# A change to a kernel

A Trainium2 kernel in raw Bass. Each change is traced through the code before it is run; then its result is given, and at the end why.

## The inputs

From the reference program:

~~~python
kernel_name = 'mk_macaron_d2_jaxref_r8_4740b2'
~~~

The reference program's inputs, by name, type and shape:

~~~text
L0_attn_x: float32 [1, 2048, 128]
L0_attn_time_decay: float32 [1, 1, 128]
L0_attn_time_first: float32 [1, 1, 128]
L0_attn_time_mix_k: float32 [1, 1, 128]
L0_attn_time_mix_v: float32 [1, 1, 128]
L0_attn_time_mix_r: float32 [1, 1, 128]
L0_attn_Wk: float32 [128, 128]
L0_attn_Wv: float32 [128, 128]
L0_attn_Wr: float32 [128, 128]
L0_attn_Wo: float32 [128, 128]
L0_ffn_router_w: float32 [128, 8]
L0_ffn_router_b: float32 [8]
L0_ffn_w1: float32 [8, 128, 512]
L0_ffn_b1: float32 [8, 512]
L0_ffn_w2: float32 [8, 512, 128]
L0_ffn_b2: float32 [8, 128]
L1_attn_gamma: float32 [128]
L1_attn_w_qkv: float32 [128, 3072]
L1_attn_w_out: float32 [1024, 128]
L1_ffn_w_gate: int32 [384, 128]
L1_ffn_w_up: int32 [384, 128]
L1_ffn_w_down: int32 [128, 384]
~~~

## The kernel

This version passes the check below. Parts that the changes do not touch are left out, as marked.

~~~python
import concourse.bass as bass
from concourse import mybir
from concourse.alu_op_type import AluOpType as ALU
from contextlib import ExitStack
fp32 = mybir.dt.float32
fp32r = mybir.dt.float32r
int32 = mybir.dt.int32
ACT = mybir.ActivationFunctionType
AX = mybir.AxisListType
ds = bass.ds
C = 128
T = 2048
CH = 512
NC = T // CH
NT = T // 128
TPC = CH // 128
E, H0 = 8, 512
HT0 = H0 // 128
UNITS = E * HT0
HEADS, DH = 16, 64
PAIRS = HEADS // 2
H1 = 384
HT1 = H1 // 128
GROUPS = NT // 2
LN_EPS = 1e-5
RMS_EPS = 1e-12
QUANT_SCALE = 1.0 / 127.0
SCORE_SCALE = DH ** -0.5
NO_STATE = -1e38
EXCLUDE = -3.0e38
LAG = 4
PV_LAG = 3
PRIME = 1
# ... lines 34 to 39 stand in the diff
PART = NT // 2
FIRST_MAXIMA = 2 * PART
V_STEPS = NT // TPC
V_SPLIT = ((0, 3), (1, 6))
SCALE_GROUP = 3
COPY_GROUP = 2
ACC = GROUPS // 2
PIECES = 4
PIECE = CH // PIECES
MOVES_HI, MOVES_LO = 4, 2
SPARE = ((((5, "sums", 0), (7, "out", 0)),
          ((4, "sums", 0), (5, "turn", 1), (6, "v", 0), (7, "out", 0)),
          ((3, "v", 1), (5, "sums", 0), (6, "turn", 0), (7, "out", 0)),
          ((3, "qk", 0), (4, "sums", 0), (5, "qk", 1), (6, "out", 0), (7, "qk", 2))),
         (((3, "v", 2), (5, "sums", 0), (7, "out", 0)),
          ((3, "v", 3), (4, "sums", 0), (5, "turn", 1), (7, "out", 0)),
          ((5, "sums", 0), (6, "turn", 0), (7, "out", 0)),
          ((3, "qk", 0), (4, "sums", 0), (5, "qk", 1), (6, "out", 0), (7, "qk", 2))))
LOW_QK = {(3, 4): 0, (3, 6): 1}
LATE_LOW = {0: 2, 2: 3}
LATE_QK = 1
LAST_ADD = 7
REST_END, NEXT_END = (0, 6), (2, 6)
OPENING_TURN = 18
LATE_OUT, END_SUMS, END_OUT = 6, 4, 5
VAR_BANK, SPREAD_BANK, DOWN_BANK = (4, 5, 4, 5), (6, 7, 6, 7), ((7, 7, 7, 7), (6, 7, 7, 7))
ATT_BANK, OPEN_BANK, LATE_BANK = (6, 0, 1, 2), (3, 0, 1, 2), 6
TICKS = 2 * NC * UNITS
TAIL = LAG + 6
HEAD_START = 18
NORMS = ((0, 0), (0, 1), (0, 2), (1, 0), (0, 3), (1, 1), (2, 0), (1, 2), (2, 1), (1, 3), (2, 2), (2, 3),
         (3, 0), (3, 1), (3, 2))
ROUTE_AT = (-18, 2, 25, 62, 99, 136, 173, 202)
FFN_NORM_AT = (222, 235, 248)
RWKV_AT = (40, 77, 114, 151)
WEIGHTS_AT = (-6, -2, 2, 6, 10, 14, 18, 22)
MOST = 112
WEIGHT_PARTS = ((0, 1), (1, 2), (2, 4), (4, 8))
N_MEAN, N_CEN, N_SQR, N_VAR, N_STD, N_REC, N_SPREAD, N_OUT = 0, 1, 2, 5, 6, 7, 10, 11
R_HIGH, R_LOGITS, R_LOW, R_TOP, R_SECOND, R_EXP, R_GATES = 12, 14, 13, 15, 16, 17, 18
R_TURN = (22, 25, 22, 22, 22, 22, 21, 21)
K_DIFF, K_MIX, K_PROJECT, K_EVICT = 12, (13, 14, 15), (15, 16, 18), (16, 17, 19)
K_MAX, K_F1, K_F2, K_Q, K_E1, K_E2 = 17, 18, 19, 20, 21, 22
K_EXP = (20, 21, 22, 23)
K_FV, K_EV, K_SCAN_B, K_DEN, K_DEN2, K_SCAN_A = 22, 24, 24, 26, 27, 29
K_LN, K_INV, K_EA, K_NUM, K_GATE, K_NR, K_NR2, K_OUT, K_PROJECT_OUT, K_ADD = 29, 30, 31, 32, 33, 34, 35, 39, 46, 47
DEQUANT_AT = (226, 230)
W_BASE, W_HI, W_LO, W2_HI, W2_LO = 0, 1, 1, 2, 3
def macaron_kernel(nc, a, out, g_scratch, l_scratch, r_scratch):
    ctx = ExitStack()
    with ctx:
        def sb(name, shape, dt=fp32, where=ctx):
            return where.enter_context(nc.sbuf_tensor(name, shape, dt))
        def sem(name):
            return ctx.enter_context(nc.semaphore(name))
        x = sb("x", [C, T])
        xn = sb("xn", [C, T])[:, :]
        x_h = sb("x_h", [C, T], fp32r)
        x_l = sb("x_l", [C, T], fp32r)
        ident = sb("ident", [128, 128])
        inv_c = sb("inv_c", [128, 128])
        ln_s = sb("ln_s", [128, NT])
        eps = sb("eps", [128, 1])
        ln_r = sb("ln_r", [128, NT])
        ln_n = sb("ln_n", [128, NT])
        gamma1 = sb("gamma1", [C, 1])
        wgu = sb("wgu", [C, 2, H1], fp32r)
        wd = sb("wd", [128, HT1, C], fp32r)
        one = ExitStack()
        w1_h = sb("w1_h", [C, E, H0], fp32r, one)
        w1_l = sb("w1_l", [C, E, H0], fp32r, one)
        w2_h = sb("w2_h", [128, E, HT0, C], fp32r, one)
# ... lines 112 to 188 left out
        ps = ctx.enter_context(nc.psum_tensor("ps", [128, 8, CH], fp32))
# ... lines 190 to 200 left out
        act_step, pool_step = sem("act_step"), sem("pool_step")
        wkv_prod, wkv_den, wkv_inv = sem("wkv_prod"), sem("wkv_den"), sem("wkv_inv")
        wkv_a, wkv_num, rwkv_added = sem("wkv_a"), sem("wkv_num"), sem("rwkv_added")
        w1_ready, w2_hi, w2_lo, rt_read = sem("w1_ready"), sem("w2_hi"), sem("w2_lo"), sem("rt_read")
        ln_mean, ln_cen, ln_sq, ln_var = sem("ln_mean"), sem("ln_cen"), sem("ln_sq"), sem("ln_var")
        ln_std, ln_rec, ln_bc, ln_out = sem("ln_std"), sem("ln_rec"), sem("ln_bc"), sem("ln_out")
        xh_done, xl_done = sem("xh_done"), sem("xl_done")
        w_hi, w_lo = sem("w_hi"), sem("w_lo")
        rt_logits, rt_diff, rt_exp, rt_gates = sem("rt_logits"), sem("rt_diff"), sem("rt_exp"), sem("rt_gates")
        gt_ps, gt_done, g_stored = sem("gt_ps"), sem("gt_done"), sem("g_stored")
        g_loaded = [sem(f"g_loaded{e}") for e in range(E)]
        h_ps, h_hi, h_done = sem("h_ps"), sem("h_hi"), sem("h_done")
        w2_done, y_gate, y_add = sem("w2_done"), sem("y_gate"), sem("y_add")
        mixed, kvr_ps, kvr_done, wkv_arg, wkv_exp = sem("mixed"), sem("kvr_ps"), sem("kvr_done"), sem("wkv_arg"), sem("wkv_exp")
        wkv_out, o_ps = sem("wkv_out"), sem("o_ps")
        f_ps, f_sigmoid, f_silu, f_prod, f_hi, f_lo, f_down = (
            sem("f_ps"), sem("f_sigmoid"), sem("f_silu"), sem("f_prod"), sem("f_hi"), sem("f_lo"), sem("f_down"))
        rms_std = sem("rms_std")
        qk_loaded = sem("qk_loaded")
        wv_loaded, wo_loaded = sem("wv_loaded"), sem("wo_loaded")
        qkw_hi, qkw_lo, vw_hi, vw_lo = sem("qkw_hi"), sem("qkw_lo"), sem("vw_hi"), sem("vw_lo")
        v_ps, v_out, v_hi, v_lo = sem("v_ps"), sem("v_out"), sem("v_hi"), sem("v_lo")
        proj_ps, hi_done, lo_done = sem("proj_ps"), sem("hi_done"), sem("lo_done")
        hi_moved = [sem("hi_moved0"), sem("hi_moved1")]
        first_moved, rest_moved = [sem(f"first_moved{n}") for n in range(NC)], sem("rest_moved")
        lo_moved = [[sem(f"lo_moved{i}{j}") for j in range(2)] for i in range(2)]
        m_ready, mt_ps, mt_done, m_loaded = sem("m_ready"), sem("mt_ps"), sem("mt_done"), sem("m_loaded")
        st_ps, raw_done, ph_done, pl_done, pv_done = (
            sem("st_ps"), sem("raw_done"), sem("ph_done"), sem("pl_done"), sem("pv_done"))
        s_ps, s_max = sem("s_ps"), sem("s_max")
        half_sum, all_sum, l_ps, l_done, o_done = (
            sem("half_sum"), sem("all_sum"), sem("l_ps"), sem("l_done"), sem("o_done"))
        l_stored, l_loaded = sem("l_stored"), sem("l_loaded")
        r_ready, r_stored, r_loaded, o_scaled = sem("r_ready"), sem("r_stored"), sem("r_loaded"), sem("o_scaled")
        out_ps, out_add = sem("out_ps"), sem("out_add")
        end_l, end_r, end_o = sem("end_l"), sem("end_r"), sem("end_o")
        stored = sem("stored")
        block = ctx.enter_context(nc.Block())
        def chunk(c):
            return ds(c * CH, CH)
        def sums_bank(c):
            return 6 + c % 2
        def spare_bank(c):
            return 6 + (c + 1) % 2
        def chunk_of(head, c):
            return NC * head + c
        def before(head, c, by):
            c -= by
            while c < 0:
                head, c = head - 1, c + NC
            return head, c
        def exists(head):
            return not isinstance(head, int) or head >= 0
        def wait_hi_moved(eng, head, par, n):
            eng.wait_ge(hi_moved[par], 16 * MOVES_HI * (2 * (head - (2 if par == 0 else par)) + n + 1))
        def wait_lo_moved(eng, head, par, n):
            eng.wait_ge(lo_moved[par][n % 2], 16 * MOVES_LO * (head - (2 if par == 0 else par) + n // 2 + 1))
        def wait_first_moved(eng, n):
            eng.wait_ge(first_moved[n], 16 * 4)
        def slots(g):
            return p_raw[:, g if g < ACC else g + 1, :, :].rearrange("p n b -> p b n")
        def spare_plan(head, c, par, project, has_next):
            plan = []
            for at, kind, n in SPARE[par][c]:
                if kind in ("v", "qk") and not project:
                    continue
                if kind == "turn" and n == 0 and not has_next:
                    continue
                if kind == "sums" and not exists(before(head, c, 1)[0]):
                    continue
                if kind == "out" and not exists(before(head, c, 2)[0]):
                    continue
# ... lines 273 to 278 stand in the diff
                return [(head, AHEAD + rest + i) for i in range(REST_OF_MAXIMA[c][g])]
            return [(head + 1, ahead + i) for i in range(NEXT_MAXIMA[c][g])] if has_next else []
        def wait_x(eng, k, c):
            if k == 0:
                eng.wait_ge(x_loaded[c], 16)
            elif k == 2:
                eng.wait_ge(rwkv_added, c + 1)
            elif k == 1 or k == 3:
                eng.wait_ge(y_add, E * ((k // 2) * NC + c + 1))
            elif k == 5:
                eng.wait_ge(out_add, NC * (HEADS - 1) + c + 1)
            else:
                eng.wait_ge(x_ready, PRIME + c + 1)
        def norm_index(k, c):
            return NORMS.index((k, c))
        def varied(t):
            return sum(b + N_VAR < t for b in ROUTE_AT + RWKV_AT + FFN_NORM_AT)
        def turned(t):
            return sum(b + turn < t for b, turn in zip(ROUTE_AT, R_TURN))
        def read(t):
            return sum(b + R_LOGITS < t for b in ROUTE_AT)
        def added(t):
            return sum(b + K_PROJECT_OUT < t for b in RWKV_AT)
        def earlier_norms(i, rwkv):
            return sum(k in ((1,) if rwkv else (0, 2)) for k, _ in NORMS[:i])
        CONST = 3 + E + 2
        L1_CONST = 3
        @block.sync
        def _(sp):
            def load_x(c):
                sp.dma_start(x[:, chunk(c)], a["xT"][:, chunk(c)]).then_inc(x_loaded[c], 16)
            def load_weights(i):
                lo, hi = WEIGHT_PARTS[i]
                for rows in (slice(0, MOST), slice(MOST, C - 1)):
                    sp.dma_start(w1_raw[rows, lo:hi, :], a["w1T"][rows, lo:hi, :]).then_inc(w1_loaded[i], 16)
                sp.dma_start(w1_base[:, lo:hi, :],
                             a["w1T"][C - 1:C, lo:hi, :].to_broadcast([C, hi - lo, H0])).then_inc(w1_loaded[i], 16)
            def load_second_weights(i):
                lo, hi = WEIGHT_PARTS[i]
                sp.dma_start(w2_raw[:, lo:hi, :, :], a["w2T"][:, lo:hi, :, :]).then_inc(w2_loaded[i], 16)
            load_x(0)
            load_weights(0)
            sp.dma_start(b1[:, :], a["b1T"].rearrange("p e a -> p (e a)")).then_inc(b1_loaded, 16)
            sp.dma_start(rw[:, :], a["router_w"]).then_inc(small_loaded, 16)
            sp.dma_start(rb[:, :], a["router_b"].rearrange("(a e) -> a e", a=1).to_broadcast([128, E])).then_inc(small_loaded, 16)
            sp.dma_start(b2[:, :], a["b2T"]).then_inc(small_loaded, 16)
            sp.wait_ge(const_row, 1)
            sp.dma_start(x_h[C - 1:C, :].bitcast(fp32), h_l[0:1, :, :].rearrange("p a n -> p (a n)").bitcast(fp32)).then_inc(row_loaded, 16)
            load_second_weights(0)
            load_weights(1)
            sp.wait_ge(b1_done, 1)
            sp.dma_start(w1_raw[C - 1:C, :, :].rearrange("p e n -> p (e n)"), b1_row[:, :]).then_inc(b1_moved, 16)
            load_second_weights(1)
            load_x(1)
            load_weights(2)
            load_second_weights(2)
            for c in range(2, NC):
                load_x(c)
            load_weights(3)
            load_second_weights(3)
            sp.dma_start(rwkv_w[:, :, :], a["rwkv_wT"]).then_inc(rwkv_loaded, 16)
            sp.dma_start(mix[:, :], a["mix"]).then_inc(rwkv_loaded, 16)
            sp.dma_start(gamma1[:, :], a["gamma"]).then_inc(l1_loaded, 16)
            for j in range(2 * NC):
                if j == 2 * NC - 1:
                    sp.wait_ge(rwkv_added, NC)
                    sp.dma_start(wgu_i, a["w_gate_upT"]).then_inc(l1_loaded, 16)
                    sp.dma_start(wd_i, a["w_downT"]).then_inc(l1_loaded, 16)
                sp.wait_ge(gt_done, j + 1)
                rows = g_scratch[j // NC, :, chunk(j % NC)]
                sp.dma_start(rows, g_t[:, :]).then_inc(g_stored, 16)
                sp.wait_ge(g_stored, 16 * (j + 1))
# ... lines 351 to 465 left out
            for c in range(NC):
                sp.wait_ge(x_ready, PRIME + NC + c + 1)
# ... lines 468 to 470 left out
        def _(pool):
# ... lines 472 to 484 left out
            def low_weights(t):
                for e, base in enumerate(WEIGHTS_AT):
# ... lines 487 to 493 left out
            def low_x(t):
                for j, base in enumerate(ROUTE_AT):
# ... lines 496 to 500 left out
                for c, base in enumerate(FFN_NORM_AT):
# ... lines 502 to 509 left out
            def rwkv(t):
                for c, base in enumerate(RWKV_AT):
# ... lines 512 to 548 left out
            def low_product(k, c):
                at = k * NC + c
                for ht in range(HT1):
                    pool.wait_ge(f_hi, at * HT1 + ht + 1)
                    pool.wait_ge(f_down, PRIME + at)
# ... lines 554 to 633 left out
        def _(pe):
# ... lines 635 to 679 left out
            def route(t):
                for j, base in enumerate(ROUTE_AT):
# ... lines 682 to 697 left out
                for c, base in enumerate(FFN_NORM_AT):
                    norm(3, c, t - base, t)
            def rwkv(t):
                for c, base in enumerate(RWKV_AT):
# ... lines 702 to 752 left out
            def gate_and_up(k, c, tiles=range(HT1)):
                pe.wait_ge(xl_done, NC * (2 * k + 2) + c + 1)
                for ht in tiles:
                    pe.wait_ge(f_prod, PRIME + max((k * NC + c - 1) * HT1 + ht + 1, 0))
# ... lines 757 to 766 left out
            def down(k, c):
# ... lines 768 to 771 left out
                else:
                    pe.wait_ge(x_ready, PRIME + NC * k + c)
# ... lines 774 to 779 left out
            def first_ffn():
# ... lines 781 to 789 left out
                gate_and_up(0, 2, (1, 2))
                down(0, 1)
                gate_and_up(0, 3)
                pe.wait_ge(ln_out, NC * 3 + NC)
                mean(4, 0, ATT_BANK[0])
                down(0, 2)
                variances(4, 0, ATT_BANK[0])
                pe.wait_ge(f_prod, PRIME + HT1 * (NC - 1) + 1)
                mean(4, 1, ATT_BANK[1])
                spread(4, 0, ATT_BANK[0])
                down(0, 3)
            def last_ffn():
                for c in range(NC):
                    mean(5, c, c)
                variances(5, 0, VAR_BANK[0])
                variances(5, 1, VAR_BANK[1])
                spread(5, 0, SPREAD_BANK[0])
                pe.wait_ge(ln_std, NC * 5 + 1)
                variances(5, 2, VAR_BANK[2])
                pe.wait_ge(ln_std, NC * 5 + 2)
                variances(5, 3, VAR_BANK[3])
                spread(5, 1, SPREAD_BANK[1])
                gate_and_up(1, 0)
                pe.wait_ge(ln_out, NC * 5 + 1)
                spread(5, 2, SPREAD_BANK[2])
                gate_and_up(1, 1)
                pe.wait_ge(ln_out, NC * 5 + 2)
                spread(5, 3, SPREAD_BANK[3])
                down(1, 0)
                gate_and_up(1, 2)
                down(1, 1)
                gate_and_up(1, 3)
                down(1, 2)
                down(1, 3)
            def norm_and_project():
                variances(4, 1, ATT_BANK[1])
                mean(4, 2, ATT_BANK[2])
                spread(4, 1, ATT_BANK[1])
                pe.wait_ge(f_prod, PRIME + HT1 * (NC - 1) + 2)
                mean(4, 3, ATT_BANK[3])
                variances(4, 2, ATT_BANK[2])
                pe.wait_ge(l1_const, L1_CONST)
                pe.wait_ge(qkw_lo, 1)
                first_projection(0)
                spread(4, 2, ATT_BANK[2])
                variances(4, 3, ATT_BANK[3])
                first_projection(1)
                spread(4, 3, ATT_BANK[3])
                first_projection(2)
                first_projection(3)
            def first_projection(n):
                pe.wait_ge(xl_done, NC * 3 + n + 1)
                project_qk(0, n, OPEN_BANK[n])
            def project_qk(par, c, bank):
                w_hi_ = qk_h[par][:, :, :].rearrange("p a d -> p (a d)")
                w_lo_ = qk_l[par][:, :, :].rearrange("p a d -> p (a d)")
                split_product(ps[:, bank, :], w_hi_, w_lo_, x_h[:, chunk(c)], x_l[:, chunk(c)], True, True).then_inc(proj_ps, 1)
            def project_v(b, bank):
                for t in range(TPC):
                    tile = slice((TPC * b + t) * 128, (TPC * b + t) * 128 + 128)
                    o = ps[:, bank, t * 128:t * 128 + 128]
                    mm(o, x_h[:, tile], wv_hl[:, 1, :], start=True, stop=False)
                    mm(o, x_h[:, tile], wv_hl[:, 0, :], start=False, stop=False)
                    last = mm(o, x_l[:, tile], wv_hl[:, 0, :], start=False, stop=True)
                last.then_inc(v_ps, 1)
            def score_pair(head, par, q, first_bank=4):
                it, half = PAIR_AT[q]
                if q == PAIR_AT.index((0, half)) and head == 0:
                    for n in (2 * half, 2 * half + 1):
                        wait_first_moved(pe, n)
                elif q == PAIR_AT.index((0, half)):
# ... lines 861 to 867 stand in the diff
                              start=True, stop=True)
                last.then_inc(s_ps, 1)
            def turn_maxima(head, par, part, bank):
                tiles = ds(part * PART, PART)
                pe.wait_ge(m_ready, 2 * head + part + 1)
                mm(ps[0:PART, bank, 0:128], m_col[par][:, tiles], ident[:, :],
                   start=True, stop=True).then_inc(mt_ps, 1)
            def scores_t(head, par, c, g):
                n = GROUPS * chunk_of(head, c) + g
                if g == 0 and c % 2 == 0:
                    pe.wait_ge(m_loaded, 16 * (2 * head + c // 2 + 1))
                if not (isinstance(n, int) and n < 2):
                    pe.wait_ge(raw_done, n - 1)
                    pe.wait_ge(ph_done, n - 1)
                for j in range(2):
                    jt = 2 * g + j
                    st = ps[:, 2 * (g % 2) + j, :]
                    mm(st, ka[par][:, jt * 128:jt * 128 + 128], qa[par][:, ds(c * CH, CH)], start=True, stop=False)
                    last = mm(st, kb[par][:, jt * 128:jt * 128 + 128], qb[par][:, ds(c * CH, CH)], start=False, stop=True)
                last.then_inc(st_ps, 1)
            def values(head, par, c, g):
                n = GROUPS * chunk_of(head, c) + g
                if c == 0 and g == 0:
                    pe.wait_ge(v_lo, head + 1)
                pe.wait_ge(ph_done, n + 1)
                pe.wait_ge(pl_done, n + 1)
                bank = sums_bank(c)
                def high(j, start, stop):
                    return mm(ps[:, bank, :], v_hl[:, par, 2 * g + j, :], p_h[:, g % 4, j, :], start=start, stop=stop)
                def low(j):
                    return mm(ps[0:DH, bank, :], v_hl[:, par, 2 * g + j, 0:DH], p_l[:, g % 4, j, :], start=False, stop=False)
                high(0, g == 0, False)
                low(0)
                low(1)
                high(1, False, g == GROUPS - 1).then_inc(pv_done, 1)
            def column_sums(head, c, bank):
                pe.wait_ge(all_sum, PIECES * (chunk_of(head, c) + 1))
                mm(ps[0:1, bank, :], inv_c[:, 0:1], l_sum[:, :], start=True, stop=True).then_inc(l_ps, 1)
            def project_out(head, par, c, bank):
                k = chunk_of(head, c)
                if c == 0:
                    pe.wait_ge(wo_loaded, 32 * (head + 1))
                pe.wait_ge(o_scaled, k + 1)
                mm(ps[:, bank, :], w_o[par][:, :], o_raw[:, c % 2, :], start=True, stop=True).then_inc(out_ps, 1)
            def evicted(head, pair, c, kind, n):
                k = chunk_of(head, c)
                if kind == "turn":
                    pe.wait_ge(mt_done, 2 * (head + 1 - n) + n + 1)
                elif kind == "sums":
                    pe.wait_ge(l_done, k)
                elif kind == "out":
                    pe.wait_ge(out_add, k - 1)
                elif kind == "v":
                    pe.wait_ge(v_out, V_STEPS * (pair + 1) + n + 1)
                elif kind == "qk":
                    pe.wait_ge(hi_done, NC * (head + 2) + n + 1)
                    pe.wait_ge(lo_done, NC * (head + 2) + n + 1)
            def main_chunk(pair, par, c, has_next, project, late_project):
                head = 2 * pair + par
                last = isinstance(head, int) and head == HEADS - 1
                plan = spare_plan(head, c, par, project, has_next)
                for g in range(GROUPS):
                    scores_t(head, par, c, g)
                    pairs = maxima_plan(head, c, g, has_next)
                    for of, q in pairs[:1]:
                        score_pair(of, of % 2, q)
                    if g == PV_LAG:
                        if c > 0:
                            then = (head, pair, c - 1)
                            previous = spare_plan(head, c - 1, par, project, has_next)
                        else:
                            then = (head - 1, pair + par - 1, NC - 1)
                            previous = spare_plan(head - 1, NC - 1, 1 - par, late_project, True) if exists(head - 1) else []
                            if late_project:
                                previous.append((0, "qk", 3))
                        for _, kind, n in previous[-1:]:
                            evicted(*then, kind, n)
                    if g >= PV_LAG:
                        values(head, par, c, g - PV_LAG)
                    elif exists(before(head, c, 1)[0]):
# ... lines 948 to 954 stand in the diff
                        project_qk(1 - par, NC - 1, spare)
                    spare = spare_bank(c)
                    for i, (at, kind, n) in enumerate(plan):
                        if at != g:
                            continue
                        if i == 0:
                            if exists(before(head, c, 1)[0]):
                                pe.wait_ge(o_done, chunk_of(head, c))
                        else:
                            evicted(head, pair, c, plan[i - 1][1], plan[i - 1][2])
                        scaled, summed = before(head, c, 2), before(head, c, 1)
                        if kind == "turn":
                            turn_maxima(head + 1 - n, par if n == 1 else 1 - par, n, spare)
                        elif kind == "sums":
                            column_sums(*summed, spare)
                        elif kind == "out":
                            project_out(scaled[0], par if c >= 2 else 1 - par, scaled[1], spare)
                        elif kind == "v":
                            if n == 0:
                                pe.wait_ge(vw_lo, pair + 2)
                            project_v(n, spare)
                        elif kind == "qk":
                            if n == 0:
                                pe.wait_ge(qkw_lo, head + 3)
                            project_qk(par, n, spare)
            def end_sums(head, c, bank):
                pe.wait_ge(all_sum, PIECES * (chunk_of(head, c) + 1))
                mm(ps[:, bank, :], inv_c[:, :], l_sum[:, :], start=True, stop=True).then_inc(end_l, 1)
            def end_out(bank):
                pe.wait_ge(end_o, 1)
                mm(ps[:, bank, :], w_o[(HEADS - 1) % 2][:, :], o_raw[:, (NC - 1) % 2, :], start=True, stop=True).then_inc(out_ps, 1)
            def window(pair, par, has_next, project, late_project):
# ... lines 987 to 993 stand in the diff
                        turn_maxima(0, 0, 0, 0)
                    if 1 <= q <= NC:
                        n = q - 1
                        if n == 0:
                            pe.wait_ge(qkw_lo, 2)
                        pe.wait_ge(lo_done, n + 1)
                        pe.wait_ge(hi_done, n + 1)
                        project_qk(1, n, OPEN_BANK[n])
                    elif NC < q <= 2 * NC:
                        b = q - NC - 1
                        if b == 0:
                            pe.wait_ge(vw_lo, 1)
                        pe.wait_ge(lo_done, NC + b + 1)
# ... lines 1007 to 1013 stand in the diff
                window(0, 1, True, True, True)
                for pair in range(1, PAIRS - 1):
                    window(pair, 0, True, True, True)
                    window(pair, 1, True, True, True)
                window(PAIRS - 1, 0, True, False, True)
                window(PAIRS - 1, 1, False, False, False)
                for g in range(GROUPS - PV_LAG, GROUPS):
                    values(HEADS - 1, 1, NC - 1, g)
                end_sums(HEADS - 1, NC - 1, END_SUMS)
                pe.wait_ge(out_add, NC * HEADS - 2)
                project_out(HEADS - 1, 1, NC - 2, LATE_OUT)
                end_out(END_OUT)
            mixtures()
            first_ffn()
            norm_and_project()
            attention()
            last_ffn()
        @block.scalar
        def _(act):
            af = nc.scalar.activation
            def square(k, c):
                act.wait_ge(ln_cen, NC * k + c + 1)
                af(late_sqr[:, chunk(c)], late_cen[:, chunk(c)], ACT.Square).then_inc(ln_sq, 1)
            def deviation(k, c, bank):
                act.wait_ge(ln_var, NC * k + c + 1)
                af(ln_s[:, TPC * c:TPC * c + TPC], ps[:, bank, 0:TPC], ACT.Sqrt, bias=eps[:, 0:1]).then_inc(ln_std, 1)
                if k == 4:
                    af(ln_n[:, TPC * c:TPC * c + TPC], ps[:, bank, 0:TPC], ACT.Sqrt, scale=float(C)).then_inc(rms_std, 1)
            def high_part(j, c):
                act.wait_ge(ln_out, NC * (0, 2, 3, 4, 5)[j] + c + 1)
                af(x_h[:, chunk(c)], xn[:, chunk(c)], ACT.Copy).then_inc(xh_done, 1)
            def high_weights(t):
                for e, base in enumerate(WEIGHTS_AT):
                    if t - base == W_HI:
                        act.wait_ge(w1_ready, e + 1)
                        act.wait_ge(b1_moved, 16)
                        af(w1_h[:, e, :], w1_raw[:, e, :], ACT.Copy).then_inc(w_hi, 1)
                    if t - base == W2_HI:
                        act.wait_ge(w2_loaded[[e < hi for _, hi in WEIGHT_PARTS].index(True)], 16)
                        af(w2_h[:, e, :, :].rearrange("p a n -> p (a n)"), w2_raw[:, e, :, :].rearrange("p a n -> p (a n)"),
                           ACT.Copy).then_inc(w2_hi, 1)
            def norm(k, c, at):
                i = norm_index(k, c)
                if at == N_SQR:
                    act.wait_ge(ln_cen, i + 1)
                    af(sqr[:, :], cen[:, :], ACT.Square).then_inc(ln_sq, 1)
                elif at == N_STD:
                    act.wait_ge(ln_var, i + 1)
                    af(ln_s[:, 0:TPC], ps[:, 7, 0:TPC], ACT.Sqrt, bias=eps[:, 0:1]).then_inc(ln_std, 1)
            def route(t):
                for j, base in enumerate(ROUTE_AT):
                    at, k, c = t - base, 2 * (j // NC), j % NC
                    norm(k, c, at)
                    if at == R_HIGH:
                        act.wait_ge(ln_out, norm_index(k, c) + 1)
                        af(x_h[0:C - 1, chunk(c)], xn[0:C - 1, chunk(c)], ACT.Copy).then_inc(xh_done, 1)
                    elif at == R_EXP:
                        act.wait_ge(rt_diff, j + 1)
                        af(rt[:, 3, :], rt[:, 2, :], ACT.Exp).then_inc(rt_exp, 1)
                    elif at == R_TURN[j] + 1:
                        act.wait_ge(gt_ps, j + 1)
                        if j > 0:
                            act.wait_ge(g_stored, 16 * j)
                        af(g_t[:, :], ps[0:E, 7, :], ACT.Copy, scale=0.5).then_inc(gt_done, 1)
                for c, base in enumerate(FFN_NORM_AT):
                    norm(3, c, t - base)
                    if t - base == R_HIGH:
                        high_part(2, c)
            def rwkv(t):
                for c, base in enumerate(RWKV_AT):
                    at = t - base
# ... lines 1085 to 1122 left out
            def high_products(k, c):
                at = k * NC + c
                for ht in range(HT1):
                    act.wait_ge(f_prod, PRIME + at * HT1 + ht + 1)
                    act.wait_ge(f_down, PRIME + at)
# ... lines 1128 to 1235 left out
            def main_chunk(pair, par, c, has_next, project, late_project):
                head = 2 * pair + par
                last = isinstance(head, int) and head == HEADS - 1
                plan = spare_plan(head, c, par, project, has_next)
# ... lines 1240 to 1259 left out
            def window(pair, par, has_next, project, late_project):
                main_chunk(pair, par, 0, has_next, project, late_project)
# ... lines 1262 to 1265 left out
                for c in range(1, NC):
                    main_chunk(pair, par, c, has_next, project, late_project)
# ... lines 1268 to 1294 left out
        def _(dve):
# ... lines 1296 to 1298 left out
            for primed in (x_ready, s_max, f_prod, f_down):
                nc.vector.sem_inc(primed, PRIME)
# ... lines 1301 to 1331 left out
            def base_weights(t):
                for e, base in enumerate(WEIGHTS_AT):
# ... lines 1334 to 1358 left out
            def route(t):
                for j, base in enumerate(ROUTE_AT):
# ... lines 1361 to 1381 left out
                for c, base in enumerate(FFN_NORM_AT):
# ... lines 1383 to 1393 left out
            def rwkv(t):
                for c, base in enumerate(RWKV_AT):
# ... lines 1396 to 1476 left out
            def add_down(k, c):
                dve.wait_ge(f_down, PRIME + k * NC + c + 1)
# ... lines 1479 to 1538 left out
                        wait_lo_moved(dve, head, par, n - 2)
                    else:
                        wait_lo_moved(dve, head - 1, 1 - par, NC - 2 + n)
                stt(lo.bitcast(fp32r), ps[:, bank, :], qk_scale[:, 0:1], hi, ALU.mult, ALU.subtract).then_inc(lo_done, 1)
            def first_half_sum(head, c, i):
                k = chunk_of(head, c)
                cols = slice(i * PIECE, i * PIECE + PIECE)
                if i == 0:
                    dve.wait_ge(raw_done, GROUPS * k + GROUPS // 2)
                    if not (isinstance(k, int) and k == 0):
                        dve.wait_ge(all_sum, PIECES * k)
                nc.vector.tensor_reduce(p_raw[:, ACC, cols, 0], p_raw[:, 0:ACC, cols, :].rearrange("p g n b -> p n g b"),
                                        AX.XY, ALU.add).then_inc(half_sum, 1)
            def whole_sum(head, c, i):
                k = chunk_of(head, c)
                cols = slice(i * PIECE, i * PIECE + PIECE)
                if i == 0:
                    dve.wait_ge(raw_done, GROUPS * (k + 1))
                    dve.wait_ge(half_sum, PIECES * (k + 1))
                    if k > 0:
                        dve.wait_ge(l_ps, k)
                nc.vector.tensor_reduce(l_sum[:, cols], p_raw[:, ACC:GROUPS + 1, cols, :].rearrange("p g n b -> p n g b"),
                                        AX.XY, ALU.add).then_inc(all_sum, 1)
            def maximum(head, q, first_bank=4):
                it, half = PAIR_AT[q]
                dve.wait_ge(s_ps, MAXIMA * head + q + 1)
                nc.vector.tensor_reduce(m_part[:, it, half:half + 1], ps[:, first_bank:first_bank + 2, :].rearrange("p b n -> p (b n)"),
                                        AX.X, ALU.max).then_inc(s_max, 1)
            def maxima_end(head, par, part):
                tiles = ds(part * PART, PART)
                dve.wait_ge(s_max, PRIME + MAXIMA * head + (FIRST_MAXIMA if part == 0 else MAXIMA))
                nc.vector.tensor_reduce(m_col[par][:, tiles], m_part[:, tiles, :], AX.X, ALU.max, negate=True).then_inc(m_ready, 1)
            def invert(head, c):
                k = chunk_of(head, c)
                dve.wait_ge(l_loaded, 16 * (k + 1))
                if not (isinstance(k, int) and k == 0):
                    dve.wait_ge(o_scaled, k)
                nc.vector.reciprocal(r_col[:, c % 2, :], l_col[:, c % 2, :]).then_inc(r_ready, 1)
            def add_out(head, c, bank):
                dve.wait_ge(out_ps, chunk_of(head, c) + 1)
                stt(x[:, chunk(c)], ps[:, bank, :], 1.0 / C, x[:, chunk(c)], ALU.mult, ALU.add).then_inc(out_add, 1)
            def end_invert(bank):
                dve.wait_ge(end_l, 1)
                nc.vector.reciprocal(qk_hi, ps[:, bank, :]).then_inc(end_r, 1)
            def end_scale():
                dve.wait_ge(end_r, 1)
                dve.wait_ge(o_done, NC * HEADS)
                at = o_raw[:, (NC - 1) % 2, :]
                tt(at, at, qk_hi, ALU.mult).then_inc(end_o, 1)
            def main_chunk(pair, par, c, has_next, project, late_project):
                head = 2 * pair + par
                last = isinstance(head, int) and head == HEADS - 1
                summed = before(head, c, 1)
                for g in range(GROUPS):
                    if g >= GROUPS // 2:
                        first_half_sum(head, c, g - GROUPS // 2)
                    elif exists(summed[0]):
                        whole_sum(*summed, g)
                    if c == 0 and g in LATE_LOW and late_project:
                        low_qk(head + 1, 1 - par, LATE_LOW[g], spare_bank(NC - 1), qk_hi, qk_low[LATE_LOW[g] % 2], True)
                    if (c, g) in LOW_QK and project:
                        low_qk(head + 2, par, LOW_QK[c, g], spare_bank(c), qk_hi, qk_low[LOW_QK[c, g] % 2], True)
                    if g == 0:
                        scaled, added = before(head, c, 2), before(head, c, 3)
                        if c > 0 and exists(added[0]):
                            add_out(*added, spare_bank(c - 1))
                        if exists(scaled[0]):
                            invert(*scaled)
                    if (c, g) == REST_END:
                        maxima_end(head, par, 1)
                    if (c, g) == NEXT_END and has_next:
# ... lines 1610 to 1623 stand in the diff
                    if 1 <= q <= NC:
                        n = q - 1
                        low_qk(1, 1, n, OPEN_BANK[n], low_half[:, chunk(NC + n)], high_half[:, chunk(NC + n)], False)
                window(0, 0, True, True, False)
                window(0, 1, True, True, True)
                for pair in range(1, PAIRS - 1):
                    window(pair, 0, True, True, True)
                    window(pair, 1, True, True, True)
                window(PAIRS - 1, 0, True, False, True)
                window(PAIRS - 1, 1, False, False, False)
                invert(HEADS - 1, NC - 2)
                for i in range(PIECES):
                    whole_sum(HEADS - 1, NC - 1, i)
                end_invert(END_SUMS)
                end_scale()
                add_out(HEADS - 1, NC - 2, LATE_OUT)
                add_out(HEADS - 1, NC - 1, END_OUT)
            mixtures()
            first_ffn()
            norm_and_project()
            attention()
            last_ffn()
def kernel(**inputs):
    import numpy as np
    import concourse.bacc as bacc
    from concourse.bass_utils import run_bass_kernel_spmd
    g = {n: np.asarray(v) for n, v in inputs.items()}
    laid = {
        "xT": g["L0_attn_x"][0].T,
        "router_w": g["L0_ffn_router_w"],
        "router_b": g["L0_ffn_router_b"],
        "w1T": g["L0_ffn_w1"].transpose(1, 0, 2),
        "b1T": g["L0_ffn_b1"].reshape(E, HT0, 128).transpose(2, 0, 1),
        "w2T": g["L0_ffn_w2"].reshape(E, HT0, 128, C).transpose(2, 0, 1, 3),
        "b2T": g["L0_ffn_b2"].T,
        "rwkv_wT": np.stack([g["L0_attn_" + n].T for n in ("Wk", "Wv", "Wr", "Wo")], axis=1),
        "mix": np.stack([g["L0_attn_" + n].reshape(C) for n in
                         ("time_mix_k", "time_mix_v", "time_mix_r", "time_decay", "time_first")], axis=1),
        "gamma": g["L1_attn_gamma"].reshape(C, 1),
        "w_qkv": g["L1_attn_w_qkv"],
        "w_out": g["L1_attn_w_out"],
        "w_gate_upT": np.stack([g["L1_ffn_w_gate"].T, g["L1_ffn_w_up"].T], axis=1),
        "w_downT": g["L1_ffn_w_down"].T.reshape(HT1, 128, C).transpose(1, 0, 2),
    }
    nc = bacc.Bacc("TRN2", target_bir_lowering=False, num_devices=1)
    arrays, aps = {}, {}
    for name, v in laid.items():
        v = np.ascontiguousarray(v)
        arrays[f"in_{name}"] = v
        aps[name] = nc.dram_tensor(f"in_{name}", v.shape, mybir.dt.from_np(v.dtype), kind="ExternalInput").ap()
    out = nc.dram_tensor("out_xT", (C, T), fp32, kind="ExternalOutput").ap()
    g_scratch = nc.dram_tensor("g_scratch", (2, E, T), fp32, kind="Internal").ap()
    l_scratch = nc.dram_tensor("l_scratch", (HEADS, T), fp32, kind="Internal").ap()
    r_scratch = nc.dram_tensor("r_scratch", (HEADS, T), fp32, kind="Internal").ap()
    macaron_kernel(nc, aps, out, g_scratch, l_scratch, r_scratch)
    r = run_bass_kernel_spmd(nc, [arrays], core_ids=[0])
    return np.ascontiguousarray(r.results[0]["out_xT"].T).reshape(1, T, C)
~~~

## The check

Each version is built for the chip and then run in the instruction-level simulator with its race detector on. The run must end, and the outputs must be finite and agree with the reference within bounds. A version can fail by a data race, a semaphore race, a deadlock, NaN or inf, wrong values, a read of memory that it has not written, or a refusal by the build. The simulator fills memory that was never written with NaN and refuses most reads of bytes that still belong to an earlier tile.

## Change 1, to the kernel above

~~~diff
--- before.py
+++ after.py
@@ -34,6 +34,9 @@
 REST_OF_MAXIMA = ((1, 1, 1, 1, 1, 1, 0, 0), (0,) * 8, (0,) * 8, (0,) * 8)
 NEXT_MAXIMA = ((0, 0, 0, 0, 0, 0, 1, 1), (1,) * 8, (1,) * 8, (1,) * 8)
 AHEAD = sum(map(sum, NEXT_MAXIMA))
+FIRST_REST = (2, 2, 2, 1, 1, 1, 0, 0)
+FIRST_AHEAD = AHEAD + sum(REST_OF_MAXIMA[0]) - sum(FIRST_REST)
+DOUBLE = FIRST_AHEAD + 2 * FIRST_REST.count(2)
 PAIR_AT = ([(it, 0) for it in range(8)] + [(it, 1) for it in range(8)]
            + [(it, half) for it in range(8, NT) for half in range(2)])
 MAXIMA = 2 * NT
@@ -273,6 +276,9 @@
                 plan.append((at, kind, n))
             return plan
         def maxima_plan(head, c, g, has_next):
+            if head == 0 and c == 0 and FIRST_REST[g] > 0:
+                done = FIRST_AHEAD + sum(FIRST_REST[:g])
+                return [(head, done + i) for i in range(FIRST_REST[g])]
             rest = sum(map(sum, REST_OF_MAXIMA[:c])) + sum(REST_OF_MAXIMA[c][:g])
             ahead = sum(map(sum, NEXT_MAXIMA[:c])) + sum(NEXT_MAXIMA[c][:g])
             if REST_OF_MAXIMA[c][g] > 0:
@@ -861,7 +867,7 @@
                     wait_hi_moved(pe, head, par, 2 * half + 1)
                     for n in (2 * half, 2 * half + 1):
                         wait_lo_moved(pe, head, par, n)
-                free = q if head > 0 or q >= AHEAD else max(q - 1, 0)
+                free = max(q - 1, 0) if head == 0 and q < DOUBLE else q
                 pe.wait_ge(s_max, PRIME + MAXIMA * head + free)
                 for b in range(2):
                     last = mm(ps[:, first_bank + b, :], qa[par][:, it * 128:it * 128 + 128], ka[par][:, chunk(2 * half + b)],
@@ -948,7 +954,7 @@
                         earlier = before(head, c, 1)
                         values(earlier[0], par if c > 0 else 1 - par, earlier[1], GROUPS - PV_LAG + g)
                     for of, q in pairs[1:]:
-                        score_pair(of, of % 2, q)
+                        score_pair(of, of % 2, q, 6)
                     if c == 0 and g == LATE_QK and late_project:
                         spare = spare_bank(NC - 1)
                         evicted(head - 1, pair + par - 1, NC - 1, "qk", 2)
@@ -987,7 +993,7 @@
                 for c in range(NC):
                     main_chunk(pair, par, c, has_next, project, late_project)
             def attention():
-                for q in range(AHEAD):
+                for q in range(FIRST_AHEAD):
                     score_pair(0, 0, q, 4 + 2 * (q % 2))
                     if q == OPENING_TURN:
                         pe.wait_ge(v_out, V_STEPS)
@@ -1007,7 +1013,6 @@
                         pe.wait_ge(hi_done, NC + b + 1)
                         project_v(b, OPEN_BANK[b])
                 pe.wait_ge(mt_done, 1)
-                pe.wait_ge(s_max, PRIME + AHEAD)
                 pe.wait_ge(rest_moved, 16 * 2 * NC)
                 pe.wait_ge(rows_ready, 2)
                 window(0, 0, True, True, False)
@@ -1610,14 +1615,14 @@
                         maxima_end(head + 1, 1 - par, 0)
                     if (c, g) == (NC - 1, LAST_ADD):
                         add_out(head, c - 2, spare_bank(c))
-                    for of, q in maxima_plan(head, c, g, has_next):
-                        maximum(of, q)
+                    for i, (of, q) in enumerate(maxima_plan(head, c, g, has_next)):
+                        maximum(of, q, 4 + 2 * i)
             def window(pair, par, has_next, project, late_project):
                 main_chunk(pair, par, 0, has_next, project, late_project)
                 for c in range(1, NC):
                     main_chunk(pair, par, c, has_next, project, late_project)
             def attention():
-                for q in range(AHEAD):
+                for q in range(FIRST_AHEAD):
                     maximum(0, q, 4 + 2 * (q % 2))
                     if q == FIRST_MAXIMA - 1:
                         maxima_end(0, 0, 0)
~~~

### Trace

1. The diff, hunk by hunk.
 - Constants: `FIRST_REST`, `FIRST_AHEAD`, `DOUBLE`.
 - `maxima_plan`: head 0, chunk 0 returns one or two score pairs per step, numbered from `FIRST_AHEAD`.
 - `score_pair`: the `free` count in the PE wait on `s_max` changes for head 0.
 - PE `main_chunk`: the second pair of a step goes to `first_bank` 6, so PSUM banks 6 and 7.
 - PE `attention`: the opening loop runs `FIRST_AHEAD` trips.
 - PE `attention`: `pe.wait_ge(s_max, PRIME + AHEAD)` is removed.
 - DVE `main_chunk` and `attention`: reads at `4 + 2 * i`, and `FIRST_AHEAD` opening trips.

2. Constants. `NEXT_MAXIMA` sums to 2 + 8 + 8 + 8, so `AHEAD` = 26. `REST_OF_MAXIMA[0]` sums to 6. `FIRST_REST` sums to 2+2+2+1+1+1 = 9. So `FIRST_AHEAD` = 26 + 6 - 9 = 23 and `DOUBLE` = 23 + 2·3 = 29. `MAXIMA` = 32, and 23 + 9 = 32, so every pair of head 0 is computed once. The opening covers q = 0..22. The window covers 23, 24 at g=0; 25, 26 at g=1; 27, 28 at g=2; then 29, 30, 31 at g=3, 4, 5.

3. Do PE and DVE agree on banks?
 In the opening both use `4 + 2 * (q % 2)`. In the window PE uses the default 4 for the first pair and 6 for the second, and DVE uses `4 + 2 * i`, which is 4 and 6. The tables of bank starts match: q=20→4, 21→6, 22→4, 23→4, 24→6, 25→4, 26→6, 27→4, 28→6, 29→4, 30→4, 31→4.
 One thing stands out: 22 and 23 are consecutive and both sit on banks 4 and 5, because 23 opening trips are odd in number.

4. What does `free` guarantee? `s_max` is primed to 1 by `nc.vector.sem_inc(primed, PRIME)`, and each `maximum` adds 1. `pe.wait_ge(s_max, PRIME + MAXIMA * head + free)` therefore means that maxima 0..free-1 are done. The new line is `free = max(q - 1, 0) if head == 0 and q < DOUBLE else q`. So for q < 29, maxima 0..q-2 are done, which is enough only if pair q-1 lies on the other two banks.
 - q=1: free 0, the banks are 6 and 7; the maximum of q=0 is on 4 and 5. Safe.
 - q=22: free 21, maxima 0..20 done, and the last tenant of banks 4 and 5 is q=20. Safe.
 - q=23: free 22, maxima 0..21 done. The last tenant of banks 4 and 5 is q=22, whose maximum is number 22. That one is not covered.
 - q=24: free 23, maxima 0..22 done, and the last tenant of banks 6 and 7 is q=21. Safe.
 - q=25: free 24, covering q=23. Safe.
 - q=28: free 27, covering q=26. Safe.
 - q=29: free 29, covering everything before. Safe.

5. Is q=23 ordered after maximum 22 by something else on the PE queue? After the score of q=22 the loop body adds nothing: 22 is not `OPENING_TURN` (18), and it exceeds 2·NC = 8, so no projection is issued. Then come `pe.wait_ge(mt_done, 1)`, `rest_moved` at 128 and `rows_ready` at 2.
 - `mt_done` 1 follows the turn of part 0, whose `m_ready` comes from `maxima_end(0, 0, 0)` at DVE trip q=15, seven maxima earlier.
 - `rest_moved` counts DMA moves, by its threshold `16 * 2 * NC`. The increment sites of it and of `rows_ready` are among the left-out lines; nothing printed ties either of them to maximum 22.
 - The window starts with `scores_t(0, 0, 0, 0)`, which waits `m_loaded` at 16, again part 0 of the maxima only. With n = 0 the `raw_done` and `ph_done` waits are skipped. It writes banks 0 and 1.
 - `score_pair(0, 0, 23)` follows: `PAIR_AT[23]` is (11, 1), and the index of (0, 1) is 8, so no move wait applies. Only `s_max` >= 23 stands before the matmuls.
 The one line that did close this was the removed `pe.wait_ge(s_max, PRIME + AHEAD)`, whose counterpart here would be a wait for 24.

6. What does DVE do meanwhile? It issues `maximum(0, 22, 4)`, which waits `s_ps` >= 23 and reads `ps[:, 4:6, :]`. PE, once maximum 21 has signalled, may issue q=23 writing `ps[:, 4, :]` and `ps[:, 5, :]` on all 128 partitions. Nothing orders the write after the read. The Trainium skill's PSUM page says TensorE writing and VectorE reading the same bank and quadrant at once is a collision error and the hardware does not arbitrate. Beyond the collision, the reduction may see scores of tile 11 instead of its own tile.

7. Is the overlap real in time? Maximum 22 reduces 1024 PSUM columns per lane, at about one per DVE cycle, close to a microsecond. PE's work before q=23 is the four matmuls of `scores_t`, and the waits in between are likely met already or shortly. A late `m_loaded` could hide the overlap in time, but a detector that goes by ordering needs no actual overlap.

8. Remaining places. Do banks 6 and 7 clash with `values` and the spare bank in chunk 0? `sums_bank(0)` is 6 and `spare_bank(0)` is 7. `values` for head 0 first runs at g=3, after `score_pair` of q=29, which waits for maxima 0..28, so q=28 on banks 6 and 7 has been read. The (0, 0) spare plan has "sums" and "out" only, and both are dropped for head 0. This closes.

9. Could the new order deadlock? At g=0, q=24 waits for maximum 22, an opening trip of DVE. At g=1, q=25 waits for maximum 23, which DVE does at g=0. DVE's `first_half_sum` starts at g=4 and waits on `raw_done` 4, fed by the scores of g=0..3, which PE issues before. `REST_END` at (0, 6) waits `s_max` = 33, reached at g=5. No cycle appears in the printed lines.

10. At g=6 and 7 `FIRST_REST` is 0, so the old path runs: head 1, q=0 and 1, with free = q + 32. That waits for all earlier maxima and is safe on bank 4.

11. Weighing. The fault is one spot: q=23 overwrites banks 4 and 5 while maximum 22 may still read them, since the lag-by-one wait assumes alternating bank pairs and the odd opening length breaks the alternation just where the joining wait was taken out. Wrong values could follow from it, but the unordered PSUM access is met first. The forecast is a data race between PE's matmul of q=23 and DVE's reduction of q=22.

Verdict before the run: it fails with a data race (chance of passing: 4 in 100).

### Result

The version failed with a data race.

~~~text
PsumBankConflict: PSUM bank conflict (core 0): PE WRITE(ps) and the earlier DVE READ(ps) both use PSUM bank 4, partitions 0-31, and nothing orders them: the earlier instruction is DVE instruction #707 and engine PE is only synchronized with DVE instructions through #706.
Prior Instruction I-22866 : DVE TensorReduce wait:S[s_ps]>=23 out=[dt.float32@m_part_set+22:[[32, 128], [1, 1]]] in=[dt.float32@ps_set+2048:[[4096, 128], [1, 1024]]] op=AluOpType.max axis=AxisListType.X  update:S[s_max]++1
Current Instruction I-7105 :  PE Matmult wait:S[s_max]>=23 out=[dt.float32@ps_set+2048:[[4096, 128], [1, 512]]] in=[dt.float32r@ka0_set+1024:[[2048, 128], [1, 512]], dt.float32r@qa0_set+1408:[[2048, 128], [1, 128]]] start_tensor_calc=True stop_tensor_calc=True tile_size=(128, 128) tile_position=(0, 0) 
~~~

## Trying a fix

Step 4 found this, and steps 5 and 6 confirmed it: DVE #707, waiting `s_ps` >= 23, is maximum 22; PE's I-7105, waiting `s_max` >= 23, is pair 23. Pair 23 alone breaks the bank alternation, so it alone needs `free` = 23, a wait for 24.

~~~diff
--- before.py
+++ after.py
@@ -868,5 +868,5 @@
                     for n in (2 * half, 2 * half + 1):
                         wait_lo_moved(pe, head, par, n)
-                free = max(q - 1, 0) if head == 0 and q < DOUBLE else q
+                free = max(q - 1, 0) if head == 0 and q < DOUBLE and q != FIRST_AHEAD else q
                 pe.wait_ge(s_max, PRIME + MAXIMA * head + free)
                 for b in range(2):
~~~

Pair 23 now waits for `s_max` >= 24, so maximum 22 has finished reading banks 4 and 5. Pairs 24 to 28 keep their lag of one, and each finds its bank pair's last tenant covered. DVE reaches maximum 22 without needing pair 23, so the wait closes no cycle. The remaining risk is a second fault behind the first, in banks 6 and 7 or in left-out lines; the printed order shows none. Chance of passing: 91 in 100.

The patched version passed the check.

The run confirms that the one changed line closes the race; the patched version was not run on a chip. The patch cures the fault and adds only the missing order. It gives up the lag of one for pair 23 and keeps all else of the change. "Pair 23 alone breaks the bank alternation" holds only below `DOUBLE`: pairs 30 and 31 also repeat banks 4 and 5, but already take `free = q`. No other printed place needs mending.

## Why change 1 failed

The lag of one holds only while consecutive pairs alternate banks; that rule comes from the code. In the kernel before the change `AHEAD` is even, q=26 took `free = q`, and `pe.wait_ge(s_max, PRIME + AHEAD)` stood before the window.

On a chip this is a real hazard (not run): the PSUM page says a TensorE write and a VectorE read of one bank and quadrant at once raise `PSUM_COLLISION`, without arbitration, and readers mostly get wrong data. Whether the two overlap depends on timing.

The trace in hindsight. Steps 4 and 5 decided it. The message's operand offsets, 1408 = 11·128 and 1024 = 2·512, confirm the pair (11, 1) for q=23.

One sentence of step 6 is false: `PAIR_AT[22]` is (11, 0), and the message's `m_part_set+22` agrees (22 = 2·11 + 0), so tile 11 is the reduction's own tile; what it could wrongly see is the other half, from the pair (11, 1). Step 10 misnames a value: there `free` is q, and the 32 comes from `MAXIMA * head`; the wait it describes is right. Step 5's "one line" is too narrow: in the kernel before the change q=26's own `free = q` asked for the same 27 as the removed wait.

Step 5 could not see the increments of `rest_moved` and `rows_ready`; the result settles that they do not order maximum 22. Its reading of `m_loaded` also rests partly on left-out lines, and is settled likewise. Whether the reduction would read scores of q=23 (step 6) and step 7's overlap in time remain not run. The deadlock checked in step 9 does not arise in the patched version.

To carry over. When a loop that alternates two buffers (here two PSUM bank pairs) under a lag-by-one wait is shortened or joined to another loop, compare the buffer of each trip with that of the trip before it, above all at the join. Where two in a row share one, recount the wait, especially if a joining wait was removed.
